# A change to a kernel

A Trainium2 kernel in raw Bass. Each change is traced through the code before it is run; then its result is given, and at the end why.

## The inputs

From the reference program:

~~~python
kernel_name = 'mk_gps_d2_gnn_r8_13fd0c'
~~~

The reference program's inputs, by name, type and shape:

~~~text
x: float32 [1250, 512]
src: int32 [21250]
dst: int32 [21250]
edge_attr_8: float32 [21250, 8]
L0_gnn_Wq: float32 [512, 512]
L0_gnn_bq: float32 [512]
L0_gnn_Wk: float32 [512, 512]
L0_gnn_bk: float32 [512]
L0_gnn_Wv: float32 [512, 512]
L0_gnn_bv: float32 [512]
L0_gnn_Wo: float32 [512, 512]
L0_gnn_bo: float32 [512]
L0_gnn_ln_att_g: float32 [512]
L0_gnn_ln_att_b: float32 [512]
L0_gnn_ln_ff_g: float32 [512]
L0_gnn_ln_ff_b: float32 [512]
L0_gnn_W1: float32 [1024, 512]
L0_gnn_b1: float32 [1024]
L0_gnn_W2: float32 [512, 1024]
L0_gnn_b2: float32 [512]
L0_mix_Wq: float32 [512, 512]
L0_mix_Wk: float32 [512, 512]
L0_mix_Wv: float32 [512, 512]
L0_mix_W1: float32 [512, 512]
L0_mix_W2: float32 [512, 512]
L0_ffn_W_f: float32 [1024, 512]
L0_ffn_b_f: float32 [512]
L0_ffn_W_i: float32 [1024, 512]
L0_ffn_b_i: float32 [512]
L0_ffn_W_c: float32 [1024, 512]
L0_ffn_b_c: float32 [512]
L0_ffn_W_o: float32 [1024, 512]
L0_ffn_b_o: float32 [512]
L1_gnn_W1: float32 [512, 256]
L1_gnn_b1: float32 [256]
L1_gnn_W2: float32 [256, 512]
L1_gnn_b2: float32 [512]
L1_mix_Wq: float32 [512, 512]
L1_mix_bq: float32 [512]
L1_mix_Wk: float32 [512, 512]
L1_mix_bk: float32 [512]
L1_mix_Wv: float32 [512, 512]
L1_mix_bv: float32 [512]
L1_mix_Wo: float32 [512, 512]
L1_mix_bo: float32 [512]
L1_ffn_Wr0: float32 [512, 4]
L1_ffn_W1_0: float32 [4, 512, 256]
L1_ffn_b1_0: float32 [4, 256]
L1_ffn_W2_0: float32 [4, 256, 512]
L1_ffn_b2_0: float32 [4, 512]
L1_ffn_Wr1: float32 [512, 8]
L1_ffn_W1_1: float32 [8, 512, 256]
L1_ffn_b1_1: float32 [8, 256]
L1_ffn_W2_1: float32 [8, 256, 512]
L1_ffn_b2_1: float32 [8, 512]
~~~

## The kernel

This version passes the check below. Parts that the changes do not touch are left out, as marked.

~~~python
from contextlib import ExitStack, contextmanager
import numpy as np
import concourse.bass as bass
from concourse import mybir
F32 = mybir.dt.float32
F16 = mybir.dt.float16
BF16 = mybir.dt.bfloat16
I32 = mybir.dt.int32
ALU = mybir.AluOpType
ACT = mybir.ActivationFunctionType
AX = mybir.AxisListType
RMAX = bass.bass_isa.ReduceOp.max
# ... lines 13 to 15 left out
C = 512
KC = C // P
RT = -(-N // P)
NP = RT * P
# ... lines 20 to 23 left out
ET = -(-E // P)
EP = ET * P
ST = (EP + RT * (P - 1)) // P
FIELDS = 3 + H
# ... lines 28 to 33 left out
class Ctx:
# ... lines 35 to 48 left out
    def link(self, eng, ins):
        self.chained += 1
        ins.then_inc(self.dve_chain, 1)
        eng.wait_ge(self.dve_chain, self.chained)
def feature_major(ap, k=KC):
    return ap.rearrange("p (k n) -> p k n", k=k)
def products(g, name, groups, evacuate, by="vector", loads=(), ring=4):
    nc = g.nc
    with ExitStack() as ctx:
        banks = [ctx.enter_context(nc.psum_tensor(f"{name}_bank{i}", [P, 512], F32)) for i in range(ring)]
        summed = ctx.enter_context(g.semaphore(f"{name}_summed"))
# ... lines 60 to 63 left out
        def _(pe):
            for n, terms in enumerate(groups):
                if n >= ring:
                    pe.wait_ge(emptied, n - ring + 1)
                rows, cols = terms[0][0].shape[-1], terms[0][1].shape[-1]
                for i, (lhsT, rhs) in enumerate(terms):
                    mm = pe.matmul(banks[n % ring][0:rows, 0:cols], lhsT, rhs,
                                   start=(i == 0), stop=(i == len(terms) - 1))
                mm.then_inc(summed, 1)
        def empty(eng):
            for n, terms in enumerate(groups):
                eng.wait_ge(summed, n + 1)
                rows, cols = terms[0][0].shape[-1], terms[0][1].shape[-1]
                evacuate(eng, n, banks[n % ring][0:rows, 0:cols]).then_inc(emptied, 1)
# ... lines 78 to 111 left out
def transposes(g, name, blocks, dst_of, dtype=F32, per_bank=4, by="vector"):
# ... lines 113 to 116 left out
    with ExitStack() as ctx:
        banks = [ctx.enter_context(nc.psum_tensor(f"{name}_bank{i}", [P, per_bank, P], dtype)) for i in range(3)]
# ... lines 119 to 122 left out
        def _(pe):
            for j, batch in enumerate(batches):
                if j >= 3:
                    pe.wait_ge(copied, j - 2)
                for i, src in enumerate(batch):
                    last = pe.transpose(banks[j % 3][0:m, i, :], src, ident[:, :])
                last.then_inc(turned, 1)
        def copy_out(eng):
            for j, batch in enumerate(batches):
                eng.wait_ge(turned, j + 1)
                src = banks[j % 3][0:m, 0:len(batch), :]
                if by == "vector":
                    ins = eng.tensor_copy(dst_of(j, len(batch)), src)
                else:
                    ins = eng.activation(dst_of(j, len(batch)), src, ACT.Copy)
# ... lines 138 to 247 left out
def tables(g, name, x, weights, biases, outs, relu=False, loads=()):
# ... lines 249 to 251 left out
    with ExitStack() as ctx:
        bank = [ctx.enter_context(nc.psum_tensor(f"{name}_bank{i}", [P, 512], F32)) for i in range(4)]
        row = ctx.enter_context(nc.sbuf_tensor(f"{name}_row", [P, 4, width], F32))
        summed = ctx.enter_context(g.semaphore(f"{name}_summed"))
# ... lines 256 to 290 left out
def sort_edges(g, src_d, dst_d, attr_d, src_by_tile_d, table, tile_node, edge, pos_i):
    nc = g.nc
    with ExitStack() as ctx:
        def sb(name, shape, dt=F32):
            return ctx.enter_context(nc.sbuf_tensor(name, shape, dt))
# ... lines 296 to 316 left out
        before = sb("before", [P, RT])
# ... lines 318 to 327 left out
        with g.semaphore("edges_in") as edges_in, nc.Block() as block:
# ... lines 329 to 334 left out
            def _(dve):
# ... lines 336 to 341 left out
                dve.tensor_copy(edge[:, :, 0], lo[:, :])
                dve.tensor_copy(edge[:, :, 1].bitcast(I32), src_i[:, :])
                dve.tensor_copy(edge[:, :, 2].bitcast(I32), dst_i[:, :])
                dve.tensor_copy(edge[:, :, 3:3 + H], attr[:, :, :])
# ... lines 346 to 388 left out
        with ExitStack() as inner:
            bank = inner.enter_context(nc.psum_tensor("node_bank", [P, 2, 512], F32))
            summed = inner.enter_context(g.semaphore("node_summed"))
# ... lines 392 to 398 left out
            def _(dve):
                dve.wait_ge(summed, 1)
                steps = [
                    lambda: dve.tensor_scalar(node_tot[:, :], bank[:, 0, 0:RT], float(P - 1), None, ALU.add),
                    lambda: dve.tensor_copy(tiles_i[:, :], node_tot[:, :]),
                    lambda: dve.tensor_scalar(tiles_i[:, :], tiles_i[:, :], 7, None, ALU.logical_shift_right),
                    lambda: dve.tensor_copy(tiles[:, :], tiles_i[:, :]),
                    lambda: dve.tensor_tensor_scan(tiles_end[:, :], tiles[:, :], zeros[:, 0:RT], 0.0,
                                                   ALU.add, ALU.add),
                    lambda: dve.tensor_tensor(first_tile[:, :], tiles_end[:, :], tiles[:, :], ALU.subtract),
                    lambda: dve.scalar_tensor_tensor(base[:, :], first_tile[:, :], float(P), bank[:, 1, 0:RT],
                                                     ALU.mult, ALU.add),
                    lambda: dve.tensor_tensor(before[:, :], run[:, :, ET - 1], total[:, :], ALU.subtract),
                    lambda: dve.tensor_tensor(base[:, :], base[:, :], before[:, :], ALU.subtract),
                    lambda: dve.tensor_tensor(run[:, :, :], run[:, :, :], count[:, :, :], ALU.subtract),
                    lambda: dve.tensor_tensor(run[:, :, :], run[:, :, :],
                                              base[:, :].unsqueeze(2).broadcast_to([P, RT, ET]), ALU.add),
                    lambda: dve.tensor_copy(start_i[:, 0, :], run[:, :, :].rearrange("p h t -> p (h t)")),
                    lambda: dve.tensor_scalar(start_i[:, 1, :], start_i[:, 0, :], P - 1, None, ALU.bitwise_and),
                    lambda: dve.tensor_scalar(start_i[:, 0, :], start_i[:, 0, :], 7, None,
                                              ALU.logical_shift_right),
                    lambda: dve.tensor_copy(start[:, :, 0, :],
                                            start_i[:, 0, :].rearrange("p (h t) -> p t h", h=RT)),
                    lambda: dve.tensor_copy(start[:, :, 1, :],
                                            start_i[:, 1, :].rearrange("p (h t) -> p t h", h=RT)),
                    lambda: dve.tensor_scalar(tile_node[0:1, :], g.tile_numbers[0:1, :], first_tile[0:1, 1:2],
                                              None, ALU.is_ge),
                ]
                for h in range(2, RT):
                    steps.append(lambda h=h: dve.scalar_tensor_tensor(
                        tile_node[0:1, :], g.tile_numbers[0:1, :], first_tile[0:1, h:h + 1],
                        tile_node[0:1, :], ALU.is_ge, ALU.add))
                for make in steps:
                    g.link(dve, make())
        transposes(g, "lo_turn", [is_lo[:, t, :] for t in range(ET)],
                   lambda j, n: is_lo_t[:, j * 8:j * 8 + n, :], BF16, per_bank=8, by="scalar")
        per_bank = 25
        banks_n = -(-ET // per_bank)
        with ExitStack() as inner:
            bank = [inner.enter_context(nc.psum_tensor(f"pick_bank{i}", [P, 512], F32)) for i in range(banks_n)]
            keyed = [inner.enter_context(g.semaphore(f"keyed{i}")) for i in range(2)]
            ranked = inner.enter_context(g.semaphore("ranked"))
            found = inner.enter_context(g.semaphore("found"))
            block = inner.enter_context(nc.Block(no_gpsimd_drain=True))
            chunks = [(a, min(KT, ET - a)) for a in range(0, ET, KT)]
            @block.tensor
            def _(pe):
                for t in range(ET):
                    q = t % per_bank
                    mm = pe.matmul(bank[t // per_bank][:, q * 2 * RT:(q + 1) * 2 * RT], is_lo_t[:, t, :],
                                   start[:, t, :, :].rearrange("p a h -> p (a h)"), start=True, stop=True)
                    if q == per_bank - 1 or t == ET - 1:
                        mm.then_inc(found, 1)
            @block.sync
            def _(sp):
                for i, (a, n) in enumerate(chunks):
                    if i >= 2:
                        sp.wait_ge(ranked, i - 1)
                    sp.dma_start(keys[:, i % 2, 0:n * P],
                                 src_by_tile_d[:, a * P:(a + n) * P].partition_broadcast(P)
                                 ).then_inc(keyed[i % 2], 16)
            @block.vector
            def _(dve):
                for b in range(banks_n):
                    n = min(per_bank, ET - b * per_bank)
                    ts = slice(b * per_bank, b * per_bank + n)
                    dve.wait_ge(found, b + 1)
                    dve.tensor_tensor(picked[:, ts, :, :],
                                      bank[b][:, 0:n * 2 * RT].rearrange("p (t a h) -> p t a h", a=2, h=RT),
                                      is_hi[:, ts, :].unsqueeze(2).broadcast_to([P, n, 2, RT]), ALU.mult)
                g.link(dve, dve.memset(rank[:, :], 0.0))
                for i, (a, n) in enumerate(chunks):
                    dve.wait_ge(keyed[i % 2], 16 * (i // 2 + 1))
                    for t in range(a, a + n):
                        ins = dve.scalar_tensor_tensor(same[:, :], keys[:, i % 2, (t - a) * P:(t - a + 1) * P],
                                                       src_f[:, t:t + 1], g.above[:, :], ALU.is_equal, ALU.mult,
                                                       accum_out=rank[:, t:t + 1])
                        g.link(dve, ins)
                    dve.memset(same[:, 0:1], 0.0).then_inc(ranked, 1)
                    g.link(dve, dve.memset(same[:, 1:2], 0.0))
                g.link(dve, dve.tensor_reduce(digits[:, :, :], picked[:, :, :, :], AX.X, ALU.add))
                g.link(dve, dve.scalar_tensor_tensor(pos[:, :], digits[:, :, 0], float(P), digits[:, :, 1],
                                                     ALU.mult, ALU.add))
                g.link(dve, dve.tensor_tensor(pos[:, :], pos[:, :], rank[:, :], ALU.add))
                dve.tensor_copy(pos_i[:, :], pos[:, :])
def scatter_and_tables(g, d, edge, pos_i, table, x, xn, outs, scale, h_scale):
    nc = g.nc
    NC = len(COLS)
    with ExitStack() as s0:
        def sb(n, shape, dt=F32):
            return s0.enter_context(nc.sbuf_tensor(f"st_{n}", shape, dt))
        def sem(n):
            return s0.enter_context(g.semaphore(f"st_{n}"))
        z, sq, rstd = sb("z", [P, KC, NP]), sb("sq", [P, KC, NP]), sb("rstd", [P, NP])
        w = [sb(f"w{n}", [P, KC, C]) for n in "qkv"]
        b = [sb(f"b{n}", [P, C]) for n in "qkv"]
        gain, shift = sb("gain", [P, KC]), sb("shift", [P, KC])
        row = sb("row", [P, 4, C])
        wh = sb("wh", [P, KC * M16 * P])
        top, bits, expo = sb("top", [P, 2]), sb("bits", [P, 1], I32), sb("expo", [P, 1])
        wh_in, topped, reduced = sem("wh_in"), sem("topped"), sem("reduced")
        mean = [s0.enter_context(nc.psum_tensor(f"st_mean{c}", [P, 512], F32)) for c in range(NC)]
        var = [s0.enter_context(nc.psum_tensor(f"st_var{c}", [P, 512], F32)) for c in range(NC)]
        bank = [s0.enter_context(nc.psum_tensor(f"st_bank{i}", [P, 512], F32)) for i in range(2)] + mean[0:2]
        scattered, x_in, w_in = sem("scattered"), sem("x_in"), sem("w_in")
        s_mean, s_centred, s_squared, s_var, s_eps, s_root, s_rstd, s_scaled = [
            sem(n) for n in ("s_mean", "s_centred", "s_squared", "s_var", "s_eps", "s_root", "s_rstd", "s_scaled")]
        z_done, summed, emptied = sem("z_done"), sem("summed"), sem("emptied")
        stored = [sem(f"stored{i}") for i in range(4)]
        jobs = [(i, r) for i in range(3) for r in range(RT)]
        loads = [(v[:, :, :].rearrange("p k n -> p (k n)"), d[f"g_W{n}"]) for v, n in zip(w, "qkv")] + [
            (v[:, :], d[f"g_b{n}"].partition_broadcast(P)) for v, n in zip(b, "qkv")] + [
            (gain[:, :], d["ln_att_g"]), (shift[:, :], d["ln_att_b"])]
        block = s0.enter_context(nc.Block())
        @block.gpsimd
        def _(pool):
            for t in range(ET):
                pool.indirect_dma_start(table, bass.IndirectOffsetOnAxis(ap=pos_i[:, t:t + 1], axis=0),
                                        edge[:, t, :], None).then_inc(scattered, 16)
            pool.wait_ge(topped, 1)
            pool.partition_all_reduce(top[:, 1:2], top[:, 0:1], P, RMAX).then_inc(reduced, 1)
            pool.wait_ge(scattered, 16 * ET)
        @block.sync
        def _(sp):
            for k in range(KC):
                sp.dma_start(x[:, k, :], d["x"][:, k * NP:(k + 1) * NP]).then_inc(x_in, 16)
            sp.dma_start(wh[:, :], d["l_Wh"]).then_inc(wh_in, 16)
            for dst, src in loads:
                sp.dma_start(dst, src).then_inc(w_in, 16)
            for n, (i, r) in enumerate(jobs):
                sp.wait_ge(emptied, n + 1)
                sp.dma_start(outs[i][r * P:(r + 1) * P, :], row[:, n % 4, :]).then_inc(stored[n % 4], 16)
            for s in range(4):
                sp.wait_ge(stored[s], 16 * len(range(s, len(jobs), 4)))
        @block.tensor
        def _(pe):
            pe.wait_ge(x_in, 16 * KC)
            for layer, src in enumerate((x, xn)):
                for c, (a, n) in enumerate(COLS):
                    if layer == 1:
                        pe.wait_ge(s_scaled, c + 1)
                    for k in range(KC):
                        mm = pe.matmul(mean[c][:, 0:n], g.mean[:, :], src[:, k, a:a + n], start=(k == 0),
                                       stop=(k == KC - 1))
                    mm.then_inc(s_mean, 1)
                for c, (a, n) in enumerate(COLS):
                    pe.wait_ge(s_squared, layer * NC + c + 1)
                    for k in range(KC):
                        mm = pe.matmul(var[c][:, 0:n], g.mean[:, :], sq[:, k, a:a + n], start=(k == 0),
                                       stop=(k == KC - 1))
                    mm.then_inc(s_var, 1)
            pe.wait_ge(z_done, KC)
            pe.wait_ge(w_in, 16 * len(loads))
            for n, (i, r) in enumerate(jobs):
                if n >= 4:
                    pe.wait_ge(emptied, n - 3)
                for k in range(KC):
                    mm = pe.matmul(bank[n % 4][:, :], z[:, k, r * P:(r + 1) * P], w[i][:, k, :], start=(k == 0),
                                   stop=(k == KC - 1))
                mm.then_inc(summed, 1)
        @block.vector
        def _(dve):
            for layer, (src, dst) in enumerate(((x, xn), (xn, z))):
                if layer == 1:
                    dve.wait_ge(wh_in, 16)
                    g.link(dve, dve.tensor_reduce(top[:, 0:1], wh[:, :], AX.X, ALU.max, apply_absolute_value=True))
                    dve.tensor_scalar(top[:, 0:1], top[:, 0:1], 2.0 ** -20, None, ALU.max).then_inc(topped, 1)
                for c, (a, n) in enumerate(COLS):
                    dve.wait_ge(s_mean, layer * NC + c + 1)
                    dve.tensor_tensor(dst[:, :, a:a + n], src[:, :, a:a + n],
                                      mean[c][:, 0:n].unsqueeze(1).broadcast_to([P, KC, n]),
                                      ALU.subtract).then_inc(s_centred, 1)
                for c, (a, n) in enumerate(COLS):
                    dve.wait_ge(s_var, layer * NC + c + 1)
                    dve.tensor_scalar(rstd[:, a:a + n], var[c][:, 0:n], EPS, None, ALU.add).then_inc(s_eps, 1)
                for c, (a, n) in enumerate(COLS):
                    dve.wait_ge(s_root, layer * NC + c + 1)
                    dve.reciprocal(rstd[:, a:a + n], rstd[:, a:a + n]).then_inc(s_rstd, 1)
                    dve.wait_ge(s_rstd, layer * NC + c + 1)
                    dve.tensor_tensor(dst[:, :, a:a + n], dst[:, :, a:a + n],
                                      rstd[:, a:a + n].unsqueeze(1).broadcast_to([P, KC, n]),
                                      ALU.mult).then_inc(s_scaled, 1)
            for n, (i, r) in enumerate(jobs):
                dve.wait_ge(summed, n + 1)
                if n >= 4:
                    dve.wait_ge(stored[n % 4], 16 * (n // 4))
                dve.tensor_tensor(row[:, n % 4, :], bank[n % 4][:, :], b[i][:, :], ALU.add).then_inc(emptied, 1)
            dve.wait_ge(reduced, 1)
            g.link(dve, dve.tensor_scalar(bits[:, :], top[:, 1:2].bitcast(I32), 23, None, ALU.logical_shift_right))
            g.link(dve, dve.tensor_copy(expo[:, :], bits[:, :]))
            g.link(dve, dve.tensor_scalar(expo[:, :], expo[:, :], -1.0, 127.0 + 127 + 13, ALU.mult, ALU.add))
            g.link(dve, dve.tensor_scalar(expo[:, :], expo[:, :], 127.0 + Z_BITS - 15, None, ALU.max))
            g.link(dve, dve.tensor_copy(bits[:, :], expo[:, :]))
            g.link(dve, dve.tensor_scalar(scale[:, 1:2].bitcast(I32), bits[:, :], 23, None, ALU.logical_shift_left))
            g.link(dve, dve.tensor_scalar(scale[:, 0:1], scale[:, 1:2], 0.5, None, ALU.mult))
            g.link(dve, dve.tensor_scalar(expo[:, :], expo[:, :], -Z_BITS, None, ALU.add))
            g.link(dve, dve.tensor_copy(bits[:, :], expo[:, :]))
            g.link(dve, dve.tensor_scalar(h_scale[:, 1:2].bitcast(I32), bits[:, :], 23, None,
                                          ALU.logical_shift_left))
            g.link(dve, dve.tensor_scalar(expo[:, :], expo[:, :], -1.0, 127.0 + 127 - 1, ALU.mult, ALU.add))
            g.link(dve, dve.tensor_copy(bits[:, :], expo[:, :]))
            dve.tensor_scalar(h_scale[:, 0:1].bitcast(I32), bits[:, :], 23, None, ALU.logical_shift_left)
        @block.scalar
        def _(act):
            for layer, dst in enumerate((xn, z)):
                for c, (a, n) in enumerate(COLS):
                    act.wait_ge(s_centred, layer * NC + c + 1)
                    act.activation(sq[:, :, a:a + n], dst[:, :, a:a + n], ACT.Square).then_inc(s_squared, 1)
                for c, (a, n) in enumerate(COLS):
                    act.wait_ge(s_eps, layer * NC + c + 1)
                    act.activation(rstd[:, a:a + n], rstd[:, a:a + n], ACT.Sqrt).then_inc(s_root, 1)
            act.wait_ge(w_in, 16 * len(loads))
            act.wait_ge(s_scaled, 2 * NC)
            for k in range(KC):
                act.activation(z[:, k, :], z[:, k, :], ACT.Identity, scale=gain[:, k:k + 1],
                               bias=shift[:, k:k + 1]).then_inc(z_done, 1)
def wait_apart(eng, passed, sem, value):
    eng.wait_ge(sem, value)
    eng.sem_inc(passed, 1)
def scores_and_mix(g, d, sorted_e, q_table, k_table, score, x, xn):
    nc = g.nc
    NC = len(COLS)
    R = 4
    Q0, K0 = 0, RT
    V0 = K0 + KC * NC
    QT, KT = V0 + RT, V0 + 2 * RT
    C0 = KT + RT
    A0 = C0 + KC
    F0 = A0 + KC * NC
    G0 = F0 + KC * NC
    GROUPS = G0 + KC * NC
    RING = 6
    with ExitStack() as s0:
        def sb(n, shape, dt=F32):
            return s0.enter_context(nc.sbuf_tensor(f"sm_{n}", shape, dt))
        def sem(n):
            return s0.enter_context(g.semaphore(f"sm_{n}"))
        q_rows, k_rows = sb("q_rows", [P, R, C]), sb("k_rows", [P, R, C])
        wa, wb, wc = sb("wa", [P, KC, C]), sb("wb", [P, KC, C]), sb("wc", [P, KC, C])
        rows, feat, v = sb("rows", [P, RT, C]), sb("feat", [P, KC, NP]), sb("v", [P, RT, C])
        qt, context = sb("qt", [P, KC, NP]), sb("context", [P, KC, C])
        small, kmax, ksum = sb("small", [P, 3, RT]), sb("kmax", [P, KC]), sb("ksum", [P, 2, KC])
        y = feature_major(v[:, :, :].rearrange("p r c -> p (r c)"))
        ring = [s0.enter_context(nc.psum_tensor(f"sm_ring{i}", [P, 512], F32)) for i in range(RING)]
        passed, free, multiplied = sem("passed"), sem("free"), sem("multiplied")
        gathered = [sem(f"gathered{i}") for i in range(R)]
        w_in, w1_in, w2_in = sem("w_in"), sem("w1_in"), sem("w2_in")
        product, cleared = sem("product"), sem("cleared")
        q_out, k_out, v_out, qt_out, kt_out, c_out, y_out, u_out, x_out = [
            sem(n) for n in ("q_out", "k_out", "v_out", "qt_out", "kt_out", "c_out", "y_out", "u_out", "x_out")]
        q_max, q_exp, q_inv, q_scaled = sem("q_max"), sem("q_exp"), sem("q_inv"), sem("q_scaled")
        k_max, k_exp, k_inv, x_y = sem("k_max"), sem("k_exp"), sem("k_inv"), sem("x_y")
        block = s0.enter_context(nc.Block())
        flat = lambda w: w[:, :, :].rearrange("p k n -> p (k n)")
        first = [Q0, K0, V0, QT, KT, C0, A0, F0, G0, GROUPS]
        outs = [q_out, k_out, v_out, qt_out, kt_out, c_out, y_out, u_out, x_out]
        def emptied(n):
            s = max(i for i in range(len(outs)) if first[i] <= n)
            return outs[s], n - first[s] + 1
        @block.gpsimd
        def _(pool):
            for t in range(ST):
                if t >= R:
                    wait_apart(pool, passed, free, t - R + 1)
                for dst, src, f in ((q_rows, q_table, 1), (k_rows, k_table, 2)):
                    pool.indirect_dma_start(dst[:, t % R, :], None, src, bass.IndirectOffsetOnAxis(
                        ap=sorted_e[:, t, f:f + 1].bitcast(I32), axis=0)).then_inc(gathered[t % R], 16)
        @block.sync
        def _(sp):
            for w, n in ((wa, "q"), (wb, "k"), (wc, "v")):
                sp.dma_start(flat(w), d[f"m_W{n}"]).then_inc(w_in, 16)
            sp.wait_ge(product, K0)
            sp.dma_start(flat(wa), d["m_W1"]).then_inc(w1_in, 16)
            sp.wait_ge(product, V0)
            sp.dma_start(flat(wb), d["m_W2"]).then_inc(w2_in, 16)
            sp.wait_ge(w1_in, 16)
            sp.wait_ge(w2_in, 16)
        @block.tensor
        def _(pe):
            def by_feature(bank, w, src, i):
                m, cs = where(i)
                for k in range(KC):
                    mm = pe.matmul(bank[:, 0:cs.stop - cs.start], w[:, k, m * P:(m + 1) * P], src[:, k, cs],
                                   start=(k == 0), stop=(k == KC - 1))
                return mm
            def by_row(bank, w, r):
                for k in range(KC):
                    mm = pe.matmul(bank[:, :], xn[:, k, r * P:(r + 1) * P], w[:, k, :], start=(k == 0),
                                   stop=(k == KC - 1))
                return mm
            pe.wait_ge(w_in, 48)
            for n in range(GROUPS):
                if n >= RING:
                    pe.wait_ge(*emptied(n - RING))
                bank = ring[n % RING]
                if n < K0:
                    mm = by_row(bank, wa, n)
                elif n < V0:
                    mm = by_feature(bank, wb, xn, n - K0)
                elif n < QT:
                    mm = by_row(bank, wc, n - V0)
                elif n < KT:
                    pe.wait_ge(q_scaled, n - QT + 1)
                    for k in range(KC):
                        mm = pe.transpose(bank[:, k * P:(k + 1) * P], rows[:, n - QT, k * P:(k + 1) * P], g.ident[:, :])
# ... lines 704 to 708 left out
                elif n < A0:
                    pe.wait_ge(kt_out, RT)
                    pe.wait_ge(v_out, RT)
                    for r in range(RT):
                        mm = pe.matmul(bank[:, :], rows[:, r, (n - C0) * P:(n - C0 + 1) * P], v[:, r, :],
# ... lines 714 to 727 left out
        def _(act):
            act.wait_ge(cleared, 1)
            for r in range(RT):
                act.wait_ge(product, Q0 + r + 1)
                act.activation(rows[:, r, :], ring[(Q0 + r) % RING][:, :], ACT.Copy).then_inc(q_out, 1)
                if r >= 1:
                    act.wait_ge(q_max, r)
                    act.activation(rows[:, r - 1, :], rows[:, r - 1, :], ACT.Exp, bias=small[:, 0, r - 1:r],
                                   accum_out=small[:, 1, r - 1:r]).then_inc(q_exp, 1)
            for i in range(KC * NC):
# ... lines 738 to 741 left out
                if i == 0:
                    act.wait_ge(q_max, RT)
                    act.activation(rows[:, RT - 1, :], rows[:, RT - 1, :], ACT.Exp, bias=small[:, 0, RT - 1:RT],
# ... lines 745 to 749 left out
            for r in range(RT):
# ... lines 751 to 757 left out
                act.activation(rows[:, r, :], rows[:, r, :], ACT.Copy, scale=small[:, 2, r:r + 1]).then_inc(q_scaled, 1)
# ... lines 759 to 762 left out
            for r in range(RT):
                act.wait_ge(product, KT + r + 1)
                act.activation(rows[:, r, :], ring[(KT + r) % RING][:, :], ACT.Copy).then_inc(kt_out, 1)
# ... lines 766 to 776 left out
        def _(dve):
            def mix(n):
                if Q0 <= n < K0:
                    r = n - Q0
                    dve.wait_ge(q_out, r + 1)
                    dve.tensor_reduce(small[:, 0, r:r + 1], rows[:, r, :], AX.X, ALU.max,
# ... lines 783 to 828 left out
def running_max(g, tag, score, start, peak, openness):
# ... lines 830 to 832 left out
    with ExitStack() as ctx:
        def sb(name, shape):
            return ctx.enter_context(nc.sbuf_tensor(f"{tag}_{name}", shape, F32))
# ... lines 836 to 860 left out
        with nc.psum_tensor(f"{tag}_carry_bank", [P, H], F32) as bank, \
# ... lines 862 to 873 left out
def segment_softmax_weights(g, sorted_e, score, table, p_table):
    nc = g.nc
    with ExitStack() as ctx:
        def sb(name, shape, dt=F32):
            return ctx.enter_context(nc.sbuf_tensor(name, shape, dt))
# ... lines 879 to 889 left out
        rows = table.rearrange("(p t) f -> p t f", p=P)
        with g.semaphore("key_cleared") as cleared, g.semaphore("keys_in") as keys_in, nc.Block() as block:
# ... lines 892 to 895 left out
            def _(sp):
                sp.wait_ge(cleared, 1)
                sp.dma_start(edge_key_i[1:P, 0:1].bitcast(F32), rows[0:P - 1, ST - 1, 1:2],
                             allow_slow_non_contiguous=True).then_inc(keys_in, 16)
                sp.dma_start(edge_key_i[0:P - 1, 1:2].bitcast(F32), rows[1:P, 0, 1:2],
# ... lines 901 to 933 left out
def attend(g, lo, dst, tile_node, v_table, weight, acc, loads):
    nc = g.nc
    R = 4
    ON_DVE = 5
    W = C + H
    with ExitStack() as s0:
        def sb(n, shape, dt=F32):
            return s0.enter_context(nc.sbuf_tensor(f"at_{n}", shape, dt))
        def sem(n):
            return s0.enter_context(g.semaphore(f"at_{n}"))
        rows = sb("rows", [P, R, C])
        onehot, apart = sb("onehot", [P, R, P]), sb("apart", [P, R, P])
        minus_lo, one = sb("minus_lo", [P, ST]), sb("one", [P, 1])
        banks = [s0.enter_context(nc.psum_tensor(f"at_bank{i}", [P, 1024], F32)) for i in range(4)]
        passed, cleared, scaled, marked, squared = (sem("passed"), sem("cleared"), sem("scaled"), sem("marked"),
                                                    sem("squared"))
        summed, added = sem("summed"), sem("added")
        gathered = [sem(f"gathered{i}") for i in range(R)]
        loaded = sem("loaded")
        block = s0.enter_context(nc.Block())
        @block.sync
        def _(sp):
            for dst, src in loads:
                sp.dma_start(dst, src).then_inc(loaded, 16)
            sp.wait_ge(loaded, 16 * len(loads))
        @block.gpsimd
        def _(pool):
            for t in range(ST):
                if t >= R:
                    wait_apart(pool, passed, summed, t - R + 1)
                pool.indirect_dma_start(rows[:, t % R, :], None, v_table,
                                        bass.IndirectOffsetOnAxis(ap=dst[:, t:t + 1], axis=0)
                                        ).then_inc(gathered[t % R], 16)
        @block.scalar
        def _(act):
            act.wait_ge(cleared, 1)
            def mark(t):
                if t >= R:
                    act.wait_ge(summed, t - R + 1)
                act.activation(apart[:, t % R, :], g.numbers_f[:, :], ACT.Square,
                               bias=minus_lo[:, t:t + 1]).then_inc(squared, 1)
                act.wait_ge(squared, t + 1)
                act.activation(onehot[:, t % R, :], apart[:, t % R, :], ACT.Relu, scale=-1.0, bias=one[:, :])
            mark(0)
            for t in range(ST):
                if t + 1 < ST:
                    mark(t + 1)
                i = t % R
                act.wait_ge(gathered[i], 16 * (t // R + 1))
                for h in range(ON_DVE, H):
                    ins = act.activation(rows[:, i, h * D:(h + 1) * D], rows[:, i, h * D:(h + 1) * D], ACT.Copy,
                                         scale=weight[:, t, h:h + 1])
                ins.then_inc(marked, 1)
        @block.vector
        def _(dve):
            g.link(dve, dve.memset(acc[:, :], 0.0))
            dve.memset(one[:, :], 1.0)
            dve.tensor_scalar(minus_lo[:, :], lo[:, :], -1.0, None, ALU.mult).then_inc(cleared, 1)
            def scale(t):
                i = t % R
                dve.wait_ge(gathered[i], 16 * (t // R + 1))
                heads = rows[:, i, 0:ON_DVE * D].rearrange("p (h d) -> p h d", h=ON_DVE)
                dve.tensor_tensor(heads, heads, weight[:, t, 0:ON_DVE].unsqueeze(2).broadcast_to([P, ON_DVE, D]),
                                  ALU.mult).then_inc(scaled, 1)
            def add(t):
                node = dve.value_load(tile_node[0:1, t:t + 1], min_val=0, max_val=RT - 1)
                dve.wait_ge(summed, t + 1)
                if t >= 1:
                    dve.wait_ge(added, t)
                at = acc[:, bass.ds(node * W, W)]
                dve.tensor_tensor(at, at, banks[t % 4][:, 0:W], ALU.add).then_inc(added, 1)
            scale(0)
            for t in range(ST):
                if t + 1 < ST:
                    scale(t + 1)
                if t >= 1:
                    add(t - 1)
            add(ST - 1)
        @block.tensor
        def _(pe):
            for t in range(ST):
                i = t % R
                pe.wait_ge(scaled, t + 1)
                pe.wait_ge(marked, t + 1)
                if t >= 4:
                    pe.wait_ge(added, t - 3)
                pe.matmul(banks[t % 4][:, 0:C], onehot[:, i, :], rows[:, i, :], start=True, stop=True)
                pe.matmul(banks[t % 4][:, C:W], onehot[:, i, :], weight[:, t, :], start=True,
                          stop=True).then_inc(summed, 1)
def kernel_body(nc, d, out):
    g = Ctx(nc)
    with ExitStack() as life:
        def sb(name, shape, dt=F32, scope=life):
            return scope.enter_context(nc.sbuf_tensor(name, shape, dt))
        def dram(name, shape, dt=F32):
            return nc.dram_tensor(name, shape, dt).ap()
        g.dve_chain = life.enter_context(nc.semaphore("dve_chain"))
        g.ident = sb("ident", [P, P])
        g.ident_bf = sb("ident_bf", [P, P], BF16)
        g.below = sb("below", [P, P])
        g.above = sb("above", [P, P])
        g.mean = sb("mean", [P, P])
        g.ones = sb("ones", [P, P])
        g.numbers = sb("numbers", [P, P], I32)
        g.numbers_f = sb("numbers_f", [P, P])
        g.sel = sb("sel", [8, 8, P])
        tile_node = sb("tile_node", [1, ST], I32)
        lo_t = sb("lo_t", [P, ST])
        dst_t = sb("dst_t", [P, ST], I32)
        q_table = dram("q_table", (NP, C))
        k_table = dram("k_table", (NP, C))
        v_table = dram("v_table", (NP, C))
        r_table = dram("r_table", (NP, 256))
        table = dram("edge_table", (ST * P, FIELDS))
        p_table = dram("p_table", (ST * P, H))
        constants(g)
        scale = sb("l_scale", [P, 2])
        h_scale = sb("l_h_scale", [P, 2])
        edge = sb("edge", [P, ET, FIELDS])
        pos_i = sb("pos_i", [P, ET], I32)
        with ExitStack() as s0:
            tile_f = sb("tile_f", [1, ST], scope=s0)
            g.tile_numbers = sb("tile_numbers", [1, ST], scope=s0)
            tile_i = sb("tile_i", [1, ST], I32, scope=s0)
            with nc.Block() as block:
                @block.gpsimd
                def _(pool):
                    pool.iota(tile_i[:, :], pattern=[[1, ST]], base=0, channel_multiplier=0)
            on_vector(g, [lambda dve: dve.tensor_copy(g.tile_numbers[:, :], tile_i[:, :])])
            sort_edges(g, d["src"], d["dst"], d["attr"], d["src_by_tile"], table, tile_f, edge, pos_i)
            on_vector(g, [lambda dve: dve.tensor_copy(tile_node[:, :], tile_f[:, :])])
        x = sb("x", [P, KC, NP])
        xn = sb("xn", [P, KC, NP])
        g.end_phase()
        scatter_and_tables(g, d, edge, pos_i, table, x, xn, [q_table, k_table, v_table], scale, h_scale)
        g.end_phase()
        with ExitStack() as s0:
            sorted_e = sb("sorted_e", [P, ST, FIELDS], scope=s0)
            score = sb("score", [P, ST, H], scope=s0)
            transfer(g, "sorted_in", [(sorted_e[:, :, :].rearrange("p t f -> p (t f)"),
                                       table.rearrange("(p t) f -> p (t f)", p=P))])
            scores_and_mix(g, d, sorted_e, q_table, k_table, score, x, xn)
            g.end_phase()
            segment_softmax_weights(g, sorted_e, score, table, p_table)
        att = ExitStack()
        agg = sb("agg", [P, RT * (C + H)], scope=att)
        w1 = sb("w1", [P, KC, HID], scope=att)
        wo_w2 = sb("wo_w2", [P, HID // P * C], scope=att)
        columns = sb("columns", [P, 24 + M16], scope=att)
        late = sb("late", [P, KC * GATES * C], scope=att)
        flat = lambda w: w[:, :, :].rearrange("p k n -> p (k n)")
        with ExitStack() as s0:
            by_tile = sb("by_tile", [P, ST, FIELDS], scope=s0)
            weight = sb("weight_t", [P, ST, H], scope=s0)
            transfer(g, "by_tile_in", [(by_tile[:, :, :], table.rearrange("(t p) f -> p t f", p=P)),
                                       (weight[:, :, :], p_table.rearrange("(t p) h -> p t h", p=P))])
            on_vector(g, [lambda dve: dve.tensor_copy(lo_t[:, :], by_tile[:, :, 0]),
                          lambda dve: dve.tensor_copy(dst_t[:, :], by_tile[:, :, 2].bitcast(I32))])
            attend(g, lo_t, dst_t, tile_node, v_table, weight, agg,
                   [(late[:, :], d["l_Wh"]), (wo_w2[:, 0:KC * C], d["g_Wo"]), (flat(w1), d["g_W1"]),
                    (columns[:, 0:4], d["g_bo"]), (columns[:, 4:12], d["g_b1"]), (columns[:, 12:16], d["g_b2"]),
                    (columns[:, 16:20], d["ln_ff_g"]), (columns[:, 20:24], d["ln_ff_b"]),
                    (columns[:, 24:24 + M16], d["l_b"])])
        g.end_phase()
        rows_and_lstm(g, d, x, xn, agg, wo_w2[:, :], w1, columns, late,
                      edge[:, :, :].rearrange("p t f -> p (t f)"), pos_i[:, :].bitcast(F32), scale, h_scale)
        att.close()
        g.end_phase()
        layer_1(g, d, x, xn, lo_t, dst_t, tile_node, r_table)
        with g.semaphore("result_out") as done, nc.Block() as block:
# ... lines 1104 to 1107 left out
W = 256
# ... lines 1109 to 1121 left out
def rows_and_lstm(g, d, x, h, acc, wo_w2, w1, columns, late, spare_rows, spare_column, scale, h_scale):
    nc = g.nc
    with ExitStack() as s0:
        def sb(name, shape, dt=F32):
            return s0.enter_context(nc.sbuf_tensor(name, shape, dt))
        def sem(name):
            return s0.enter_context(g.semaphore(f"l_{name}"))
# ... lines 1129 to 1144 left out
        blocks = acc[:, :].rearrange("p (r w) -> p r w", r=RT)
        turn = acc[:, 0:16 * 2 * SPREAD].rearrange("p (a q g e) -> p a q g e", a=2, q=2, g=GATES)
# ... lines 1147 to 1156 left out
        banks = [[s0.enter_context(nc.psum_tensor(f"l_bank{i}{q}", [P, 512], F32)) for q in range(2)]
# ... lines 1158 to 1170 left out
        def wait_pe(eng, c, i):
            eng.wait_ge(row_pe, up_to(on_pe, c, i))
        def wait_act(eng, c, i):
            eng.wait_ge(row_act, up_to(on_act, c, i))
        def wait_dve(eng, c, i):
            eng.wait_ge(row_dve, up_to(on_dve, c, i))
# ... lines 1177 to 1196 left out
        def _(pe):
# ... lines 1198 to 1284 left out
            def rows(par, q, k, first=False, signal=None):
                for half in range(2):
                    for v in range(2):
                        for j in range(4):
                            mm = pe.matmul(banks[par][q][32 * j:32 * j + 32, 0:128],
# ... lines 1290 to 1295 left out
            def step(t, par, c=0, i=None):
                pe.wait_ge(s_h[0], t + 1)
                rows(par, 0, 0, first=True)
                rows(par, 0, 1)
                rows(par, 1, 0, first=True)
                pe.wait_ge(s_h[1], t + 1)
                rows(par, 0, 2)
                rows(par, 0, 3, signal=s_gates[0])
                rows(par, 1, 1)
                rows(par, 1, 2)
                rows(par, 1, 3, signal=s_gates[1])
# ... lines 1307 to 1332 left out
        def _(act):
# ... lines 1334 to 1379 left out
            def step(t, par, row, c=0, i=None):
# ... lines 1381 to 1391 left out
                column = slice(t, t + 1) if isinstance(t, int) else bass.ds(t, 1)
# ... lines 1393 to 1406 left out
            for c in range(1, CHUNKS):
# ... lines 1408 to 1415 left out
                with act.Fori(a + STEPS + 1, a + W - 2, 2) as t:
                    step(t, 0, bass.ds(t + (1 + shift_in), 1))
                    step(t + 1, 1, bass.ds(t + (2 + shift_in), 1))
# ... lines 1419 to 1422 left out
            with act.Fori(a + W, N, 2) as t:
                step(t, 0, bass.ds(t + (1 + shift_in), 1))
                step(t + 1, 1, bass.ds(t + (2 + shift_in), 1))
        @block.vector
        def _(dve):
# ... lines 1428 to 1480 left out
            def to_columns(t, par, q):
# ... lines 1482 to 1484 left out
                dve.transpose(turn[:, par, q, :, 1:33],
                              banks[par][q][:, 0:128].rearrange("p (m r) -> p m r", r=32)).then_inc(s_turned[q], 1)
# ... lines 1487 to 1551 left out
            for par in range(2):
                for q in range(2):
                    dve.memset(banks[par][q][:, :], 0.0)
# ... lines 1555 to 1578 left out
SLOTS = 8
def layer_1(g, d, x, xn, lo_t, dst_t, tile_node, r_table):
    nc = g.nc
    flat = lambda w: w[:, :, :].rearrange("p k n -> p (k n)")
    W = 257
    with ExitStack() as s0:
# ... lines 1585 to 1591 left out
        acc = sb("c_acc", [P, RT * W])[:, :]
# ... lines 1593 to 1603 left out
        with ExitStack() as s1:
            graph_and_attention(g, d, s1, x, xn, lo_t, dst_t, tile_node, r_table, w1, b1, r, acc, wq, wk, wv, bk, bv,
# ... lines 1606 to 1608 left out
        a3 = acc.rearrange("p (r w) -> p r w", w=W)
# ... lines 1610 to 1629 left out
def graph_and_attention(g, d, s0, x, xn, lo_t, dst_t, tile_node, r_table, w1, b1, r, acc, wq, wk, wv, bk, bv, bq, bo,
                        q, k, v, kv, ks):
    nc = g.nc
    W = 257
# ... lines 1634 to 1639 left out
    def sb(n, shape, dt=F32):
        return s0.enter_context(nc.sbuf_tensor(f"ga_{n}", shape, dt))
    def sem(n):
        return s0.enter_context(g.semaphore(f"ga_{n}"))
    rows = sb("rows", [P, SLOTS, W])
    onehot = sb("onehot", [P, SLOTS, P])
# ... lines 1646 to 1648 left out
    ring = [s0.enter_context(nc.psum_tensor(f"ga_ring{i}", [P, 512], F32)) for i in range(4)]
    r_summed, r_ready, r_stored = sem("r_summed"), sem("r_ready"), sem("r_stored")
    r_added = sem("r_added")
    passed, ready, summed, added = sem("passed"), sem("ready"), sem("summed"), sem("added")
# ... lines 1653 to 1673 left out
    def _(pool):
        wait_apart(pool, passed, cleared, 1)
        wait_apart(pool, passed, r_stored, 16 * RT)
        for t in range(ST):
            if t >= SLOTS:
                wait_apart(pool, passed, summed, t - SLOTS + 1)
            pool.indirect_dma_start(rows[:, t % SLOTS, 0:256], None, r_table,
                                    bass.IndirectOffsetOnAxis(ap=dst_t[:, t:t + 1], axis=0)
# ... lines 1682 to 1692 left out
    def _(pe):
        def tile_sum(t):
# ... lines 1695 to 1698 left out
            pe.matmul(tile_bank[t % 4][:, 0:W], onehot[:, t % SLOTS, :], rows[:, t % SLOTS, :], start=True,
# ... lines 1700 to 1777 left out
    def _(dve):
        def prepare(t):
            if t >= SLOTS:
                dve.wait_ge(summed, t - SLOTS + 1)
            dve.tensor_scalar(onehot[:, t % SLOTS, :], g.numbers_f[:, :], lo_t[:, t:t + 1], None,
                              ALU.is_equal).then_inc(ready, 1)
        def add(t):
            node = dve.value_load(tile_node[0:1, t:t + 1], min_val=0, max_val=RT - 1)
# ... lines 1786 to 1788 left out
            at = acc[:, bass.ds(node * W, W)]
# ... lines 1790 to 1833 left out
        g.link(dve, dve.memset(acc[:, :], 0.0))
        dve.memset(kv[:, :, :], 0.0)
        dve.memset(ks[:, :, :], 0.0)
        g.link(dve, dve.memset(rows[:, :, 256:W], 1.0))
# ... lines 1838 to 1861 left out
def experts(g, d, level, n_e, src, dst):
    nc = g.nc
    F = 256 // P
    with ExitStack() as s0:
        def sb(name, shape, dt=F32):
            return s0.enter_context(nc.sbuf_tensor(f"e{level}_{name}", shape, dt))
# ... lines 1868 to 1904 left out
        for name, rows, cols in (("p", prob, prob_t), ("m", mask, mask_t)):
            transposes(g, f"e{level}_turn_{name}", [rows[:, i, :] for i in range(RT)],
# ... lines 1907 to 1913 left out
        sem = {n: s0.enter_context(g.semaphore(f"e{level}_{n}")) for n in
# ... lines 1915 to 2042 left out
~~~

## The check

Each version is built for the chip and then run in the instruction-level simulator with its race detector on. The run must end, and the outputs must be finite and agree with the reference within bounds. A version can fail by a data race, a semaphore race, a deadlock, NaN or inf, wrong values, a read of memory that it has not written, or a refusal by the build. The simulator fills memory that was never written with NaN and refuses most reads of bytes that still belong to an earlier tile.

## Change 1, to the kernel above

~~~diff
--- before.py
+++ after.py
@@ -1017,7 +1017,8 @@
                 pe.wait_ge(marked, t + 1)
                 if t >= 4:
                     pe.wait_ge(added, t - 3)
-                pe.matmul(banks[t % 4][:, 0:C], onehot[:, i, :], rows[:, i, :], start=True, stop=True)
+                node = pe.value_load(tile_node[0:1, t:t + 1], min_val=0, max_val=RT - 1)
+                pe.matmul(banks[t % 4][:, 0:C], onehot[:, i, :], acc[:, bass.ds(node * W, C)], start=True, stop=True)
                 pe.matmul(banks[t % 4][:, C:W], onehot[:, i, :], weight[:, t, :], start=True,
                           stop=True).then_inc(summed, 1)
 def kernel_body(nc, d, out):
~~~

### Trace

1. The diff has one hunk, in `attend`'s tensor block. It adds `node = pe.value_load(tile_node[0:1, t:t + 1], ...)`. The first matmul's moving operand changes from `rows[:, i, :]` to `acc[:, bass.ds(node * W, C)]`. The stationary operand `onehot[:, i, :]`, the bank slice `banks[t % 4][:, 0:C]` and the semaphores `scaled`, `marked`, `added`, `summed` stay as they were. The new reads are of `tile_node` and `acc`, both in SBUF.

2. Is the operand legal in shape and memory? `acc` is `agg`, `[P, RT * (C + H)]`, F32, in SBUF. Here `W = C + H`, and `node` runs from 0 to RT-1, so the last slice starts at (RT-1)*W and ends at (RT-1)*W + 512, inside the row. The output stays 128 x 512 fp32, exactly 2 KiB, one bank. `at_bank` is 1024 columns wide, so columns 0:512 are its first bank and `C:W` lies in its second. TensorE reads SBUF, so the operand fits.

3. Who writes `tile_node` before PE loads it? `on_vector(... tensor_copy(tile_node[:, :], tile_f[:, :]))` in `kernel_body`, several blocks earlier. Nobody writes it inside `attend`, and DVE's `add` already loads the same elements there. No new hazard comes from the load. No printed line shows `value_load` on `pe`; the printed lines give no reason for a refusal.

4. Is `acc` written before the first PE read? DVE begins with `g.link(dve, dve.memset(acc[:, :], 0.0))`, which waits for completion on `dve_chain`. Only afterwards is `scale(0)` issued with `.then_inc(scaled, 1)`. PE at t=0 waits `scaled >= 1`, so the memset has landed. The t=0 read sees zeros, which closes the unwritten-memory and NaN questions for the first trip.

5. Is the PE read of `acc` ordered against DVE's adds? `add(t)` waits `summed >= t + 1`, then reads and writes `acc[:, bass.ds(node * W, W)]`, then raises `added`. PE's only wait on it is `if t >= 4: pe.wait_ge(added, t - 3)`.
 - t=0: no add can run before `summed` reaches 1, so the read is alone.
 - t=1: PE waits `scaled >= 2` and `marked >= 2`. DVE's order is scale(0), scale(1), scale(2), add(0). `scaled` = 2 comes before add(0), and `marked` comes from ScalarE, which never waits on `added`. `summed` = 1 releases add(0). Nothing orders matmul 1's read against add(0)'s write.
 - t=4: PE waits `added >= 1`, so add(0) is done. Does another wait cover the rest? DVE's list up to scale(4) holds add(0), add(1), add(2): scale(4) is issued at loop trip 3, after trip 2's add(1) and before trip 3's add(2). `scaled >= 5` therefore follows issue of add(1), while add(2) and add(3) remain free of matmul 4.
 - t=ST-1: `added >= ST-4` is demanded, and add(ST-2) can again run beside the read.

6. Do the bytes overlap? They do whenever neighbouring tiles share a node value. `tile_node` counts the `first_tile[h]` values that are at or below the tile number. ST = (EP + RT*(P-1))//P is about ET + RT - 1 slots for only RT values. With ET above 1, ST exceeds RT, so the nondecreasing sequence with at most RT values must repeat between neighbours somewhere. There `acc[:, node*W : node*W+512]` is read by matmul t while add(t-1) writes the same columns. The order of the two engines is open in both directions.

7. Does the removed read of `rows` leave a loose end? Pool still waits `summed` t-R+1 before regathering slot t % R. PE raises `summed` only after `scaled` and `marked` for that tile, so the writes of DVE and ScalarE to the slot are finished. The gather stays ordered. All increments and waits still balance, so no hang and no semaphore race follow.

8. What values result? The first sum multiplies a one-hot matrix by zeros, so nothing is ever added to feature columns from `rows`. The gathered v rows are lost, while columns C:W still hold the weight sums. The features stay at zero, finite, and far from the reference.

9. Weighing: the unordered PE read of `acc` against DVE's `add(t-1)` exists on every schedule and is met inside `attend`. The wrong features are also certain, but they appear only when outputs are compared at the end. The race detector should report the `acc` conflict first. A build refusal has no support in the printed lines.

Verdict before the run: it fails with a data race (chance of passing: 2 in 100).

### Result

The version failed with a data race.

~~~text
RaceCondition: Single-core race (core 0)
READ(agg) without proper synchronization with prior op WRITE(agg) which is DVE instruction #766, but this READ is only synchronized with DVE instructions through #764.
Prior Instruction I-8083 : DVE TensorTensor out=[dt.float32@agg_set:R[DVE_tmp_8088][[5200, 128], [1, 520]]] in=[dt.float32@agg_set:R[DVE_tmp_8088][[5200, 128], [1, 520]], dt.float32@at_bank0_set:[[1024, 128], [1, 520]]] op=AluOpType.add  update:S[at_added]++1
Current Instruction I-11624 :  PE Matmult out=[dt.float32@at_bank1_set:[[1024, 128], [1, 512]]] in=[dt.float32@agg_set:R[PE_tmp_11622][[5200, 128], [1, 512]], dt.float32@at_onehot_set+128:[[512, 128], [1, 128]]] start_tensor_calc=True stop_tensor_calc=True tile_size=(128, 128) tile_position=(0, 0) 
~~~

## Trying a fix

Step 5 found it: `at_bank1` marks matmul 1, reading `agg` while add(0), DVE #766 on `at_bank0`, is unordered; synchronization reaches #764. Step 8's lost `rows` also needs cure. A wait for `added >= t`, and `acc` carried into PSUM beside the gathered sum, keep the change's read.

~~~diff
--- before.py
+++ after.py
@@ -1001,6 +1001,7 @@
                 if t >= 1:
                     dve.wait_ge(added, t)
-                at = acc[:, bass.ds(node * W, W)]
-                dve.tensor_tensor(at, at, banks[t % 4][:, 0:W], ALU.add).then_inc(added, 1)
+                dve.tensor_copy(acc[:, bass.ds(node * W, C)], banks[t % 4][:, 0:C])
+                at = acc[:, bass.ds(node * W + C, H)]
+                dve.tensor_tensor(at, at, banks[t % 4][:, C:W], ALU.add).then_inc(added, 1)
             scale(0)
             for t in range(ST):
@@ -1016,8 +1017,9 @@
                 pe.wait_ge(scaled, t + 1)
                 pe.wait_ge(marked, t + 1)
-                if t >= 4:
-                    pe.wait_ge(added, t - 3)
+                if t >= 1:
+                    pe.wait_ge(added, t)
                 node = pe.value_load(tile_node[0:1, t:t + 1], min_val=0, max_val=RT - 1)
-                pe.matmul(banks[t % 4][:, 0:C], onehot[:, i, :], acc[:, bass.ds(node * W, C)], start=True, stop=True)
+                pe.matmul(banks[t % 4][:, 0:C], onehot[:, i, :], rows[:, i, :], start=True, stop=False)
+                pe.matmul(banks[t % 4][:, 0:C], g.ident[:, :], acc[:, bass.ds(node * W, C)], start=False, stop=True)
                 pe.matmul(banks[t % 4][:, C:W], onehot[:, i, :], weight[:, t, :], start=True,
                           stop=True).then_inc(summed, 1)
~~~

Matmul t now follows add(t-1), and add(t) follows `summed`, so both directions are ordered. scale(t) precedes add(t-1) in DVE's order, so no cycle of waits forms. The identity matmul adds the old `acc` to the gathered sum; DVE copies that total and adds only the weight columns. The remaining risks are the offset `node * W + C`, which no printed line uses in this form, and rounding; both look small. Chance of passing: 86 in 100.

The patched version passed the check.

The run confirms that the order and the sums hold; the patched version was not run on a chip. The patch cures both faults and keeps PE's read of `acc`, now added to the gathered sum. It gives up the overlap of matmul t with `add(t - 1)`. `added >= t` also holds back the two matmuls that do not read `acc`, more order than they need. That `g.ident` holds the identity was taken from its name and its use in `pe.transpose`, since the lines that fill it are left out; the passing run agrees with it. No hunk was tested alone.

## Why change 1 failed

The deciding rule comes from the message: a read must be synchronized with the prior write. The Trainium skill's architecture overview agrees that engines run in parallel and are ordered only by semaphores. Before the change PE never read `acc` in `attend`; `scaled` and `marked` covered `rows[:, i, :]`.

A chip would give wrong output too (not run): by the code, the race rewrites zero with zero in columns 0:C, while the gathered v rows are lost in any order.

The trace in hindsight. Step 5 decided it, for t=1.

One statement in step 5 is false: "DVE's list up to scale(4) holds add(0), add(1), add(2)". It holds `add(0)` and `add(1)`; `add(2)` follows `scale(4)` in the same trip, as the rest of that sentence says.

The result settles step 3's doubt: `value_load` on `pe` was built. Row 5200 and width 520 give RT = 10, so step 2's last slice ends at 9*520 + 512 = 5192, inside the row. Step 8's wrong values never came to a comparison in the failing run; the patched version passes with `rows` summed again. Step 6's repeat of a node between neighbours was argued in general, not shown for tiles 0 and 1.

To carry over. When an operand is swapped for a buffer that another engine writes, list that engine's writes after the last increment the reader waits for, and check that a wait on either side orders each write to the same bytes before or after the read; a wait that guards bank reuse several trips back does not cover the later writes.
